# First full raw-engine version of the recommendation tower: per-field gather, two-layer compressed interaction with rotated field products, pooling and a three-layer top MLP

A Trainium2 kernel in raw Bass, reviewed for correctness before it was run.

## The reference

~~~python
import numpy as np
import jax
import jax.numpy as jnp
def _softmax(x, axis=-1):
    return jax.nn.softmax(x, axis=axis)
def _gelu(x):
    return jax.nn.gelu(x, approximate=True)
def _silu(x):
    return jax.nn.silu(x)
def _sigmoid(x):
    return jax.nn.sigmoid(x)
def _layernorm(x, axis=-1, eps=1e-05):
    m = jnp.mean(x, axis=axis, keepdims=True)
    v = jnp.var(x, axis=axis, keepdims=True)
    return (x - m) / jnp.sqrt(v + eps)
def _scatter_add(tgt, idx, src, axis=0):
    return tgt.at[idx].add(src)
def _segment_sum(src, seg, n):
    return jax.ops.segment_sum(src, seg, n)
kernel_name = 'mk_dlrm_tower_d1_rec_r8_a5d795'
def setup_inputs(seed: int=0):
    np.random.seed(seed)
    _w = jnp.asarray
    def _rec_inputs():
        import jax
        import jax.numpy as jnp
        _tk = jax.random.key(seed)
        dense_ctx = jax.random.normal(jax.random.fold_in(_tk, 190), (1024, 16), jnp.float32)
        ids = jnp.stack([jax.random.randint(jax.random.fold_in(_tk, 200 + f), (1024,), 0, v, jnp.int32) for f, v in enumerate([12500, 125000, 1250, 125000, 1000, 12500, 1000, 125000, 1000, 12500, 1250, 1250, 1250, 1000, 12500, 1000, 1000, 12500, 1000, 1250, 1000, 1250, 1250, 1250, 1000, 1000, 1000, 1250, 12500, 1000, 1250, 1250])], axis=1)
        tbl_0 = 0.05 * jax.random.normal(jax.random.fold_in(_tk, 500 + 0), (12500, 64), jnp.float32)
        tbl_1 = 0.05 * jax.random.normal(jax.random.fold_in(_tk, 500 + 1), (125000, 64), jnp.float32)
        tbl_2 = 0.05 * jax.random.normal(jax.random.fold_in(_tk, 500 + 2), (1250, 64), jnp.float32)
        tbl_3 = 0.05 * jax.random.normal(jax.random.fold_in(_tk, 500 + 3), (125000, 64), jnp.float32)
        tbl_4 = 0.05 * jax.random.normal(jax.random.fold_in(_tk, 500 + 4), (1000, 64), jnp.float32)
        tbl_5 = 0.05 * jax.random.normal(jax.random.fold_in(_tk, 500 + 5), (12500, 64), jnp.float32)
        tbl_6 = 0.05 * jax.random.normal(jax.random.fold_in(_tk, 500 + 6), (1000, 64), jnp.float32)
        tbl_7 = 0.05 * jax.random.normal(jax.random.fold_in(_tk, 500 + 7), (125000, 64), jnp.float32)
        tbl_8 = 0.05 * jax.random.normal(jax.random.fold_in(_tk, 500 + 8), (1000, 64), jnp.float32)
        tbl_9 = 0.05 * jax.random.normal(jax.random.fold_in(_tk, 500 + 9), (12500, 64), jnp.float32)
        tbl_10 = 0.05 * jax.random.normal(jax.random.fold_in(_tk, 500 + 10), (1250, 64), jnp.float32)
        tbl_11 = 0.05 * jax.random.normal(jax.random.fold_in(_tk, 500 + 11), (1250, 64), jnp.float32)
        tbl_12 = 0.05 * jax.random.normal(jax.random.fold_in(_tk, 500 + 12), (1250, 64), jnp.float32)
        tbl_13 = 0.05 * jax.random.normal(jax.random.fold_in(_tk, 500 + 13), (1000, 64), jnp.float32)
        tbl_14 = 0.05 * jax.random.normal(jax.random.fold_in(_tk, 500 + 14), (12500, 64), jnp.float32)
        tbl_15 = 0.05 * jax.random.normal(jax.random.fold_in(_tk, 500 + 15), (1000, 64), jnp.float32)
        tbl_16 = 0.05 * jax.random.normal(jax.random.fold_in(_tk, 500 + 16), (1000, 64), jnp.float32)
        tbl_17 = 0.05 * jax.random.normal(jax.random.fold_in(_tk, 500 + 17), (12500, 64), jnp.float32)
        tbl_18 = 0.05 * jax.random.normal(jax.random.fold_in(_tk, 500 + 18), (1000, 64), jnp.float32)
        tbl_19 = 0.05 * jax.random.normal(jax.random.fold_in(_tk, 500 + 19), (1250, 64), jnp.float32)
        tbl_20 = 0.05 * jax.random.normal(jax.random.fold_in(_tk, 500 + 20), (1000, 64), jnp.float32)
        tbl_21 = 0.05 * jax.random.normal(jax.random.fold_in(_tk, 500 + 21), (1250, 64), jnp.float32)
        tbl_22 = 0.05 * jax.random.normal(jax.random.fold_in(_tk, 500 + 22), (1250, 64), jnp.float32)
        tbl_23 = 0.05 * jax.random.normal(jax.random.fold_in(_tk, 500 + 23), (1250, 64), jnp.float32)
        tbl_24 = 0.05 * jax.random.normal(jax.random.fold_in(_tk, 500 + 24), (1000, 64), jnp.float32)
        tbl_25 = 0.05 * jax.random.normal(jax.random.fold_in(_tk, 500 + 25), (1000, 64), jnp.float32)
        tbl_26 = 0.05 * jax.random.normal(jax.random.fold_in(_tk, 500 + 26), (1000, 64), jnp.float32)
        tbl_27 = 0.05 * jax.random.normal(jax.random.fold_in(_tk, 500 + 27), (1250, 64), jnp.float32)
        tbl_28 = 0.05 * jax.random.normal(jax.random.fold_in(_tk, 500 + 28), (12500, 64), jnp.float32)
        tbl_29 = 0.05 * jax.random.normal(jax.random.fold_in(_tk, 500 + 29), (1000, 64), jnp.float32)
        tbl_30 = 0.05 * jax.random.normal(jax.random.fold_in(_tk, 500 + 30), (1250, 64), jnp.float32)
        tbl_31 = 0.05 * jax.random.normal(jax.random.fold_in(_tk, 500 + 31), (1250, 64), jnp.float32)
        _rk = jax.random.fold_in(_tk, 7)
        W_top1 = 0.0693375 * jax.random.normal(jax.random.fold_in(_tk, 801), (208, 512), jnp.float32)
        W_top2 = 0.0441942 * jax.random.normal(jax.random.fold_in(_tk, 802), (512, 256), jnp.float32)
        W_top3 = 0.0625 * jax.random.normal(jax.random.fold_in(_tk, 803), (256, 1), jnp.float32)
        b_top1 = jnp.zeros((512,), jnp.float32)
        b_top2 = jnp.zeros((256,), jnp.float32)
        return (dense_ctx, ids, tbl_0, tbl_1, tbl_2, tbl_3, tbl_4, tbl_5, tbl_6, tbl_7, tbl_8, tbl_9, tbl_10, tbl_11, tbl_12, tbl_13, tbl_14, tbl_15, tbl_16, tbl_17, tbl_18, tbl_19, tbl_20, tbl_21, tbl_22, tbl_23, tbl_24, tbl_25, tbl_26, tbl_27, tbl_28, tbl_29, tbl_30, tbl_31, W_top1, b_top1, W_top2, b_top2, W_top3)
    dense_ctx, ids, tbl_0, tbl_1, tbl_2, tbl_3, tbl_4, tbl_5, tbl_6, tbl_7, tbl_8, tbl_9, tbl_10, tbl_11, tbl_12, tbl_13, tbl_14, tbl_15, tbl_16, tbl_17, tbl_18, tbl_19, tbl_20, tbl_21, tbl_22, tbl_23, tbl_24, tbl_25, tbl_26, tbl_27, tbl_28, tbl_29, tbl_30, tbl_31, W_top1, b_top1, W_top2, b_top2, W_top3 = _rec_inputs()
    def _L0_rec_setup():
        import jax, jax.numpy as jnp
        import numpy as np
        B, F, D = (256, 32, 64)
        LAYER_SIZE = (128, 128)
        def _cin_layer(h, x0, W, b):
            bsz, H, d = h.shape
            M = x0.shape[1]
            z = jnp.einsum('bhd,bmd->bhmd', h, x0).reshape(bsz, H * M, d)
            out = jnp.einsum('bcd,oc->bod', z, W) + b[None, :, None]
            return jax.nn.relu(out)
        key = jax.random.key(seed)
        k1, k2, k3 = jax.random.split(key, 3)
        inputs = jax.random.normal(k1, (B, F, D), dtype=jnp.float32)
        W0 = jax.random.normal(k2, (LAYER_SIZE[0], F * F), dtype=jnp.float32) * 0.03
        b0 = jnp.zeros((LAYER_SIZE[0],), dtype=jnp.float32)
        W1 = jax.random.normal(k3, (LAYER_SIZE[1], LAYER_SIZE[0] // 2 * F), dtype=jnp.float32) * 0.03
        b1 = jnp.zeros((LAYER_SIZE[1],), dtype=jnp.float32)
        return {'inputs': inputs, 'W0': W0, 'b0': b0, 'W1': W1, 'b1': b1}
    _L0_rec_all = _L0_rec_setup()
    _L0_rec_in = {k: v for k, v in _L0_rec_all.items() if k in ('W0', 'b0', 'W1', 'b1')}
    del _L0_rec_all
    return {'dense_ctx': dense_ctx, 'ids': ids, 'tbl_0': tbl_0, 'tbl_1': tbl_1, 'tbl_2': tbl_2, 'tbl_3': tbl_3, 'tbl_4': tbl_4, 'tbl_5': tbl_5, 'tbl_6': tbl_6, 'tbl_7': tbl_7, 'tbl_8': tbl_8, 'tbl_9': tbl_9, 'tbl_10': tbl_10, 'tbl_11': tbl_11, 'tbl_12': tbl_12, 'tbl_13': tbl_13, 'tbl_14': tbl_14, 'tbl_15': tbl_15, 'tbl_16': tbl_16, 'tbl_17': tbl_17, 'tbl_18': tbl_18, 'tbl_19': tbl_19, 'tbl_20': tbl_20, 'tbl_21': tbl_21, 'tbl_22': tbl_22, 'tbl_23': tbl_23, 'tbl_24': tbl_24, 'tbl_25': tbl_25, 'tbl_26': tbl_26, 'tbl_27': tbl_27, 'tbl_28': tbl_28, 'tbl_29': tbl_29, 'tbl_30': tbl_30, 'tbl_31': tbl_31, 'W_top1': W_top1, 'b_top1': b_top1, 'W_top2': W_top2, 'b_top2': b_top2, 'W_top3': W_top3, 'L0_rec_W0': _L0_rec_in['W0'], 'L0_rec_b0': _L0_rec_in['b0'], 'L0_rec_W1': _L0_rec_in['W1'], 'L0_rec_b1': _L0_rec_in['b1']}
def reference(dense_ctx, ids, tbl_0, tbl_1, tbl_2, tbl_3, tbl_4, tbl_5, tbl_6, tbl_7, tbl_8, tbl_9, tbl_10, tbl_11, tbl_12, tbl_13, tbl_14, tbl_15, tbl_16, tbl_17, tbl_18, tbl_19, tbl_20, tbl_21, tbl_22, tbl_23, tbl_24, tbl_25, tbl_26, tbl_27, tbl_28, tbl_29, tbl_30, tbl_31, W_top1, b_top1, W_top2, b_top2, W_top3, L0_rec_W0, L0_rec_b0, L0_rec_W1, L0_rec_b1):
    import jax
    import jax.numpy as jnp
    def _L0_rec_ref(inputs, W0, b0, W1, b1):
        import jax, jax.numpy as jnp
        import numpy as np
        B, F, D = (256, 32, 64)
        LAYER_SIZE = (128, 128)
        def _cin_layer(h, x0, W, b):
            bsz, H, d = h.shape
            M = x0.shape[1]
            z = jnp.einsum('bhd,bmd->bhmd', h, x0).reshape(bsz, H * M, d)
            out = jnp.einsum('bcd,oc->bod', z, W) + b[None, :, None]
            return jax.nn.relu(out)
        out0 = _cin_layer(inputs, inputs, W0, b0)
        half = LAYER_SIZE[0] // 2
        next_hidden = out0[:, :half, :]
        direct0 = out0[:, half:, :]
        direct1 = _cin_layer(next_hidden, inputs, W1, b1)
        result = jnp.concatenate([direct0, direct1], axis=1)
        return jnp.sum(result, axis=-1)
    e = jnp.stack([tbl_0[ids[:, 0]], tbl_1[ids[:, 1]], tbl_2[ids[:, 2]], tbl_3[ids[:, 3]], tbl_4[ids[:, 4]], tbl_5[ids[:, 5]], tbl_6[ids[:, 6]], tbl_7[ids[:, 7]], tbl_8[ids[:, 8]], tbl_9[ids[:, 9]], tbl_10[ids[:, 10]], tbl_11[ids[:, 11]], tbl_12[ids[:, 12]], tbl_13[ids[:, 13]], tbl_14[ids[:, 14]], tbl_15[ids[:, 15]], tbl_16[ids[:, 16]], tbl_17[ids[:, 17]], tbl_18[ids[:, 18]], tbl_19[ids[:, 19]], tbl_20[ids[:, 20]], tbl_21[ids[:, 21]], tbl_22[ids[:, 22]], tbl_23[ids[:, 23]], tbl_24[ids[:, 24]], tbl_25[ids[:, 25]], tbl_26[ids[:, 26]], tbl_27[ids[:, 27]], tbl_28[ids[:, 28]], tbl_29[ids[:, 29]], tbl_30[ids[:, 30]], tbl_31[ids[:, 31]]], axis=1)
    z = _L0_rec_ref(e, L0_rec_W0, L0_rec_b0, L0_rec_W1, L0_rec_b1)
    z = z.reshape(z.shape[0], -1)
    h = jnp.concatenate([z, dense_ctx], axis=1)
    h = jnp.maximum(h @ W_top1 + b_top1, 0.0)
    h = jnp.maximum(h @ W_top2 + b_top2, 0.0)
    y = h @ W_top3
    return y
_drawn_inputs = setup_inputs
def setup_inputs(seed=0):
    import zlib
    import numpy as np
    out = dict(_drawn_inputs(seed))
    spreads = {'b_top1': (0.0, 2.0),
     'b_top2': (0.0, 2.0),
     'L0_rec_b0': (0.0, 0.1),
     'L0_rec_b1': (0.0, 0.605)}
    factors = {'tbl_0': 8.0,
     'tbl_1': 8.0,
     'tbl_2': 8.0,
     'tbl_3': 8.0,
     'tbl_4': 8.0,
     'tbl_5': 8.0,
     'tbl_6': 8.0,
     'tbl_7': 8.0,
     'tbl_8': 8.0,
     'tbl_9': 8.0,
     'tbl_10': 8.0,
     'tbl_11': 8.0,
     'tbl_12': 8.0,
     'tbl_13': 8.0,
     'tbl_14': 8.0,
     'tbl_15': 8.0,
     'tbl_16': 8.0,
     'tbl_17': 8.0,
     'tbl_18': 8.0,
     'tbl_19': 8.0,
     'tbl_20': 8.0,
     'tbl_21': 8.0,
     'tbl_22': 8.0,
     'tbl_23': 8.0,
     'tbl_24': 8.0,
     'tbl_25': 8.0,
     'tbl_26': 8.0,
     'tbl_27': 8.0,
     'tbl_28': 8.0,
     'tbl_29': 8.0,
     'tbl_30': 8.0,
     'tbl_31': 8.0,
     'L0_rec_W0': 8.0,
     'L0_rec_W1': 7.944,
     'dense_ctx': 21.377}
    for name, (base, spread) in spreads.items():
        noise = np.random.default_rng([zlib.crc32(name.encode()), seed]).standard_normal(out[name].shape)
        drawn = base * np.exp(spread * noise) if base else spread * noise
        out[name] = jnp.asarray(drawn.astype(out[name].dtype))
    for name, factor in factors.items():
        out[name] = (out[name] * factor).astype(out[name].dtype)
    return out
~~~

## The kernel

A first version; none has passed the check yet.

The kernel gathers 32 embedding fields for 16 samples at a time, spills them to a DRAM scratch `xs`, and reloads them as a replicated base tile and four rotated tiles, so that each vector product forms many field pairs at once. Layer 0 uses the symmetry of its pairs (direct plus mirrored weights, the diagonal halved), and layer 1 multiplies the replicated hidden rows with the same rotated tiles. Inputs, hidden rows, activations and layer-1 accumulators are double-buffered over 64 batches, and products pass through a five-slot ring from VectorE to TensorE. The pooled sums stay in SBUF and feed the top MLP at the end.

~~~python
import concourse.bass as bass
from concourse import mybir
from contextlib import ExitStack
VOCABS = [12500, 125000, 1250, 125000, 1000, 12500, 1000, 125000, 1000, 12500, 1250, 1250, 1250, 1000, 12500, 1000,
          1000, 12500, 1000, 1250, 1000, 1250, 1250, 1250, 1000, 1000, 1000, 1250, 12500, 1000, 1250, 1250]
P = 128
B = 1024
F = 32
D = 64
O = 128
HID = 64
CTX = 16
T1 = 512
T2 = 256
BS = 16
N = BS * D
NB = B // BS
BANK = 512
HALVES = N // BANK
R = 4
NT = 4
NHT = 4
UNIT = 2
RING = 5
U0 = NT // UNIT
U1 = NHT * NT // UNIT
US = U0 + U1
HALFTURN = F // 2
def build_tower(nc, table, ids, field_row, half_scale, w0_direct, w0_mirror, w0h_direct, w0h_mirror, w1,
                b0, b1, dense, wtop1, btop1, wtop2, btop2, wtop3, out):
    fp32 = mybir.dt.float32
    i32 = mybir.dt.int32
    ALU = mybir.AluOpType
    ACT = mybir.ActivationFunctionType
    AX = mybir.AxisListType.X
    ctx = ExitStack()
    with ctx:
        def sb(name, shape, dt=fp32):
            return ctx.enter_context(nc.sbuf_tensor(name, shape, dt))
        def pb(name, shape):
            return ctx.enter_context(nc.psum_tensor(name, shape, fp32))
        def sem(name):
            return ctx.enter_context(nc.semaphore(name))
        xs = nc.dram_tensor("xs", [NB, F + HALFTURN, N], fp32).ap()
        ids_sb = sb("ids_sb", [P, NB * 4], i32)
        row_of_field = sb("row_of_field", [P, 1], i32)
        rows = sb("rows", [P, NB * 4], i32)
        idx_now = [sb(f"idx_now{g}", [P, 4], i32) for g in range(2)]
        gathered = [sb(f"gathered{g}", [P, 4 * D]) for g in range(2)]
        base = [sb(f"base{b}", [P, 1, N]) for b in range(2)]
        rot = [sb(f"rot{b}", [P, NT, N]) for b in range(2)]
        lo_half = [sb(f"lo_half{b}", [HALFTURN, N]) for b in range(2)]
        hi_half = [sb(f"hi_half{b}", [HALFTURN, N]) for b in range(2)]
        hid = [sb(f"hid{b}", [P, NHT, N]) for b in range(2)]
        prods = sb("prods", [P, RING * UNIT, N])
        prod = [prods[:, u * UNIT:(u + 1) * UNIT, :] for u in range(RING)]
        prod_half = sb("prod_half", [HALFTURN, N])
        act0 = [sb(f"act0_{b}", [P, N]) for b in range(2)]
        act1 = [sb(f"act1_{b}", [P, N]) for b in range(2)]
        w0_sb = sb("w0_sb", [P, NT, O])
        w0m_sb = sb("w0m_sb", [P, NT, O])
        w0h_sb = sb("w0h_sb", [HALFTURN, O])
        w0hm_sb = sb("w0hm_sb", [HALFTURN, O])
        half_sb = sb("half_sb", [P, 1])
        w1_sb = sb("w1_sb", [P, NHT * NT, O])
        b0_sb = sb("b0_sb", [O, 1])
        b1_sb = sb("b1_sb", [O, 1])
        pooled0 = sb("pooled0", [P, B])
        pooled1 = sb("pooled1", [P, B])
        wt1a = sb("wt1a", [P, T1])
        wt1b = sb("wt1b", [P, T1])
        bt1 = sb("bt1", [P, T1 // P])
        wt2 = sb("wt2", [P, T1 // P, T2])
        bt2 = sb("bt2", [P, T2 // P])
        wt3 = sb("wt3", [P, T2 // P])
        top1 = prods[:, 0:T1 // P, :]
        top2 = prods[:, T1 // P:(T1 + T2) // P, :]
        y_sb = prods[0:1, (T1 + T2) // P, :]
        out0 = pb("out0", [O, N])
        out1 = [pb(f"out1_{b}", [O, N]) for b in range(2)]
        acc3 = pb("acc3", [P, 2, BANK])
        tops = [acc3[:, 0, :], acc3[:, 1, :]]
        ids_in = sem("ids_in")
        rows_ready = sem("rows_ready")
        idx_ready = sem("idx_ready")
        gather_done = [sem(f"gather_done{g}") for g in range(2)]
        store_done = [sem(f"store_done{g}") for g in range(2)]
        w0_in = sem("w0_in")
        w1_in = sem("w1_in")
        wtop_in = sem("wtop_in")
        w0_summed = sem("w0_summed")
        w0_ready = sem("w0_ready")
        zeroed = sem("zeroed")
        x_loaded = [sem(f"x_loaded{b}") for b in range(2)]
        hid_loaded = [sem(f"hid_loaded{b}") for b in range(2)]
        prod_ready = sem("prod_ready")
        prod_used = sem("prod_used")
        half_ready = sem("half_ready")
        half_used = sem("half_used")
        act0_ready = sem("act0_ready")
        act1_ready = sem("act1_ready")
        pooled0_done = sem("pooled0_done")
        pooled1_done = sem("pooled1_done")
        top_ready = sem("top_ready")
        top_read = sem("top_read")
        y_ready = sem("y_ready")
        y_out = sem("y_out")
        X_DMAS = 1 + NT + 2
        HID_DMAS = 6
        block = ctx.enter_context(nc.Block())
        def wait(eng, s, value):
            if not isinstance(value, int) or value > 0:
                eng.wait_ge(s, value)
        @block.sync
        def _(sp):
            sp.dma_start(ids_sb[:, :], ids).then_inc(ids_in, 16)
            sp.dma_start(row_of_field[:, :], field_row).then_inc(ids_in, 16)
            for dst, src in ((w0_sb, w0_direct), (w0m_sb, w0_mirror)):
                sp.dma_start(dst[:, :, :], src).then_inc(w0_in, 16)
            for dst, src in ((w0h_sb, w0h_direct), (w0hm_sb, w0h_mirror), (half_sb, half_scale), (b0_sb, b0)):
                sp.dma_start(dst[:, :], src).then_inc(w0_in, 16)
            def store(k, g, nth):
                sp.wait_ge(gather_done[g], nth * 64)
                lower = xs[k, 0:F, :].rearrange("m (b c) -> (m b) c", c=4 * D)
                upper = xs[k, F:F + HALFTURN, :].rearrange("m (b c) -> (m b) c", c=4 * D)
                sp.dma_start(lower, gathered[g][:, :]).then_inc(store_done[g], 16)
                sp.dma_start(upper, gathered[g][0:HALFTURN * 4, :]).then_inc(store_done[g], 16)
            def load(k, b, nth):
                wait(sp, prod_ready, (k - 1) * US - US + U0)
                wait(sp, half_ready, k - 1)
                sp.wait_ge(store_done[b], nth * 32)
                tile = xs[k, 0:F, :]
                row = N
                for r in range(1):
                    src = bass.AP(tensor=tile.tensor, offset=tile.offset, ap=[[row, F], [0, R], [1, N]])
                    sp.dma_start(base[b][:, 0, :], src).then_inc(x_loaded[b], 16)
                for t in range(NT):
                    first = xs[k, R * t:F, :]
                    src = bass.AP(tensor=first.tensor, offset=first.offset, ap=[[row, F], [row, R], [1, N]])
                    sp.dma_start(rot[b][:, t, :], src).then_inc(x_loaded[b], 16)
                sp.dma_start(lo_half[b][:, :], xs[k, 0:HALFTURN, :]).then_inc(x_loaded[b], 16)
                sp.dma_start(hi_half[b][:, :], xs[k, HALFTURN:F, :]).then_inc(x_loaded[b], 16)
            store(0, 0, 1)
            load(0, 0, 1)
            sp.dma_start(w1_sb[:, :, :], w1).then_inc(w1_in, 16)
            sp.dma_start(b1_sb[:, :], b1).then_inc(w1_in, 16)
            store(1, 1, 1)
            load(1, 1, 1)
            sp.wait_ge(zeroed, 1)
            sp.dma_start(pooled0[0:CTX, :], dense).then_inc(wtop_in, 16)
            sp.dma_start(wt1a[0:CTX, :], wtop1[HID + O:HID + O + CTX, :]).then_inc(wtop_in, 16)
            sp.dma_start(wt1a[HID:P, :], wtop1[0:HID, :]).then_inc(wtop_in, 16)
            sp.dma_start(wt1b[:, :], wtop1[HID:HID + O, :]).then_inc(wtop_in, 16)
            sp.dma_start(bt1[:, :], btop1).then_inc(wtop_in, 16)
            sp.dma_start(wt2[:, :, :], wtop2).then_inc(wtop_in, 16)
            sp.dma_start(bt2[:, :], btop2).then_inc(wtop_in, 16)
            sp.dma_start(wt3[:, :], wtop3).then_inc(wtop_in, 16)
            store(2, 0, 2)
            with sp.Fori(1, NB // 2 - 1) as j:
                load(j * 2, 0, j + 1)
                store(j * 2 + 1, 1, j + 1)
                load(j * 2 + 1, 1, j + 1)
                store(j * 2 + 2, 0, j + 2)
            load(NB - 2, 0, NB // 2)
            store(NB - 1, 1, NB // 2)
            load(NB - 1, 1, NB // 2)
            sp.wait_ge(y_ready, 2)
            sp.dma_start(out, y_sb[:, :]).then_inc(y_out, 16)
            sp.wait_ge(y_out, 16)
        @block.gpsimd
        def _(pool):
            pool.wait_ge(ids_in, 32)
            nc.gpsimd.tensor_tensor(rows[:, :], ids_sb[:, :], row_of_field[:, 0:1].to_broadcast([P, NB * 4]),
                                    ALU.add).then_inc(rows_ready, 1)
            def gather(k, g, before):
                wait(pool, store_done[g], before * 32)
                pool.wait_ge(rows_ready, 1)
                nc.gpsimd.tensor_copy(idx_now[g][:, :], rows[:, bass.ds(k * 4, 4)]).then_inc(idx_ready, 1)
                pool.wait_ge(idx_ready, k + 1)
                for s in range(4):
                    nc.gpsimd.indirect_dma_start(
                        out=gathered[g][:, s * D:(s + 1) * D], out_offset=None, in_=table,
                        in_offset=bass.IndirectOffsetOnAxis(ap=idx_now[g][:, s:s + 1], axis=0),
                    ).then_inc(gather_done[g], 16)
            gather(0, 0, 0)
            gather(1, 1, 0)
            with pool.Fori(1, NB // 2) as j:
                gather(j * 2, 0, j)
                gather(j * 2 + 1, 1, j)
        @block.vector
        def _(dve):
            dve.wait_ge(w0_in, 16 * 6)
            nc.vector.tensor_tensor(w0_sb[:, :, :], w0_sb[:, :, :], w0m_sb[:, :, :], ALU.add).then_inc(w0_summed, 1)
            nc.vector.tensor_tensor(w0h_sb[:, :], w0h_sb[:, :], w0hm_sb[:, :], ALU.add).then_inc(w0_ready, 1)
            dve.wait_ge(w0_summed, 1)
            nc.vector.tensor_scalar(w0_sb[:, 0, :], w0_sb[:, 0, :], half_sb[:, 0:1], None,
                                    ALU.mult).then_inc(w0_ready, 1)
            nc.vector.memset(pooled0[:, :], 0.0)
            nc.vector.memset(wt1a[:, :], 0.0).then_inc(zeroed, 1)
            def unit(index, slot, factor, t):
                wait(dve, prod_used, index - RING + 1)
                nc.vector.tensor_tensor(prod[slot][:, :, :], t, factor.to_broadcast([P, UNIT, N]),
                                        ALU.mult).then_inc(prod_ready, 1)
            def layer0(k, b, nth, index, slot):
                dve.wait_ge(x_loaded[b], nth * X_DMAS * 16)
                wait(dve, half_used, k)
                nc.vector.tensor_tensor(prod_half[:, :], lo_half[b][:, :], hi_half[b][:, :],
                                        ALU.mult).then_inc(half_ready, 1)
                for u in range(U0):
                    unit(index + u, (slot + u) % RING, base[b][:, 0:1, :], rot[b][:, UNIT * u:UNIT * (u + 1), :])
            def layer1(b, first, last, index, slot):
                for u in range(first, last):
                    h, tu = u // (NT // UNIT), u % (NT // UNIT)
                    unit(index + u - first, (slot + u - first) % RING, hid[b][:, h:h + 1, :],
                         rot[b][:, UNIT * tu:UNIT * (tu + 1), :])
            def pool0(k, b):
                dve.wait_ge(act0_ready, k + 1)
                nc.vector.tensor_reduce(pooled0[HID:P, bass.ds(k * BS, BS)],
                                        act0[b][HID:P, :].rearrange("p (s d) -> p s d", d=D), axis=AX,
                                        op=ALU.add).then_inc(pooled0_done, 1)
            def pool1(k, b):
                dve.wait_ge(act1_ready, k + 1)
                nc.vector.tensor_reduce(pooled1[:, bass.ds(k * BS, BS)],
                                        act1[b][:, :].rearrange("p (s d) -> p s d", d=D), axis=AX,
                                        op=ALU.add).then_inc(pooled1_done, 1)
            def step(k, b, nth, more=True, back=True):
                index = k * US + U0
                dve.wait_ge(hid_loaded[b], nth * HID_DMAS * 16)
                layer1(b, 0, U1 // 2, index, U0 % RING)
                if back:
                    pool1(k - 1, 1 - b)
                pool0(k, b)
                if more:
                    layer0(k + 1, 1 - b, nth + b, index + U1 // 2, (U0 + U1 // 2) % RING)
                    layer1(b, U1 // 2, U1, index + U1 // 2 + U0, (U0 + U1 // 2 + U0) % RING)
                else:
                    layer1(b, U1 // 2, U1, index + U1 // 2, (U0 + U1 // 2) % RING)
            layer0(0, 0, 1, 0, 0)
            step(0, 0, 1, back=False)
            step(1, 1, 1)
            with dve.Fori(1, NB // 2 - 1) as j:
                step(j * 2, 0, j + 1)
                step(j * 2 + 1, 1, j + 1)
            step(NB - 2, 0, NB // 2)
            step(NB - 1, 1, NB // 2, more=False)
            pool1(NB - 1, 1)
        @block.tensor
        def _(pe):
            def unit(index, slot, acc, weights, first, last):
                pe.wait_ge(prod_ready, index + 1)
                for t in range(UNIT):
                    for h in range(HALVES):
                        mm = nc.tensor.matmul(acc[:, h * BANK:(h + 1) * BANK], weights[:, t, :],
                                              prod[slot][:, t, h * BANK:(h + 1) * BANK],
                                              start=first and t == 0, stop=last and t == UNIT - 1)
                mm.then_inc(prod_used, 1)
            def layer0(k, index, slot):
                pe.wait_ge(half_ready, k + 1)
                wait(pe, act0_ready, k)
                for h in range(HALVES):
                    mm = nc.tensor.matmul(out0[:, h * BANK:(h + 1) * BANK], w0h_sb[:, :],
                                          prod_half[:, h * BANK:(h + 1) * BANK], start=True, stop=False)
                mm.then_inc(half_used, 1)
                for u in range(U0):
                    unit(index + u, (slot + u) % RING, out0, w0_sb[:, UNIT * u:UNIT * (u + 1), :],
                              False, u == U0 - 1)
            def layer1(b, first, last, index, slot):
                for u in range(first, last):
                    unit(index + u - first, (slot + u - first) % RING, out1[b],
                              w1_sb[:, UNIT * u:UNIT * (u + 1), :], u == 0, u == U1 - 1)
            def step(k, b, more=True):
                index = k * US + U0
                wait(pe, act1_ready, k - 1)
                layer1(b, 0, U1 // 2, index, U0 % RING)
                if more:
                    layer0(k + 1, index + U1 // 2, (U0 + U1 // 2) % RING)
                    layer1(b, U1 // 2, U1, index + U1 // 2 + U0, (U0 + U1 // 2 + U0) % RING)
                else:
                    layer1(b, U1 // 2, U1, index + U1 // 2, (U0 + U1 // 2) % RING)
            pe.wait_ge(w0_ready, 2)
            layer0(0, 0, 0)
            pe.wait_ge(w1_in, 32)
            step(0, 0)
            step(1, 1)
            with pe.Fori(1, NB // 2 - 1) as j:
                step(j * 2, 0)
                step(j * 2 + 1, 1)
            step(NB - 2, 0)
            step(NB - 1, 1, more=False)
            pe.wait_ge(wtop_in, 16 * 8)
            pe.wait_ge(pooled0_done, NB)
            pe.wait_ge(pooled1_done, NB)
            n = 0
            def group(terms, rows_):
                nonlocal n
                if n >= 2:
                    pe.wait_ge(top_read, n - 1)
                for c, (w, x) in enumerate(terms):
                    mm = nc.tensor.matmul(tops[n % 2][0:rows_, :], w, x, start=c == 0, stop=c == len(terms) - 1)
                mm.then_inc(top_ready, 1)
                n += 1
            for s in range(2):
                cols = slice(s * BANK, (s + 1) * BANK)
                for m in range(T1 // P):
                    group([(wt1a[:, m * P:(m + 1) * P], pooled0[:, cols]),
                           (wt1b[:, m * P:(m + 1) * P], pooled1[:, cols])], P)
            for s in range(2):
                cols = slice(s * BANK, (s + 1) * BANK)
                pe.wait_ge(top_read, (s + 1) * (T1 // P))
                for m in range(T2 // P):
                    group([(wt2[:, c, m * P:(m + 1) * P], top1[:, c, cols]) for c in range(T1 // P)], P)
            for s in range(2):
                cols = slice(s * BANK, (s + 1) * BANK)
                pe.wait_ge(top_read, 2 * (T1 // P) + (s + 1) * (T2 // P))
                group([(wt3[:, c:c + 1], top2[:, c, cols]) for c in range(T2 // P)], 1)
        @block.scalar
        def _(act):
            def relu0(k, b, nth):
                act.wait_ge(prod_used, U0 if isinstance(k, int) and k == 0 else k * US - U1 // 2 + U0)
                wait(act, pooled0_done, k - 1)
                if not (isinstance(nth, int) and nth == 1):
                    act.wait_ge(hid_loaded[b], (nth - 1) * HID_DMAS * 16)
                nc.scalar.activation(act0[b][:, :], out0[:, :], ACT.Relu, bias=b0_sb[:, 0:1]).then_inc(act0_ready, 1)
                act.wait_ge(act0_ready, k + 1)
                wait(act, prod_ready, (k - 1) * US + U0)
                for h in range(NHT):
                    s, q = h // 2, h % 2
                    for dst, src, rows_ in (((0, 0, F),) if q == 0 else
                                            ((0, HALFTURN, HALFTURN), (HALFTURN, 0, HALFTURN))):
                        rows_sb = act0[b][F * s + src:F * s + src + rows_, :]
                        part = rows_sb.ap[0][0]
                        act.dma_start(
                            hid[b][R * dst:R * (dst + rows_), h, :],
                            bass.AP(tensor=rows_sb.tensor, offset=rows_sb.offset, ap=[[part, rows_], [0, R], [1, N]]),
                        ).then_inc(hid_loaded[b], 16)
            def relu1(k, b, last=False):
                act.wait_ge(prod_used, k * US + U0 + (U1 if last else US))
                wait(act, pooled1_done, k - 1)
                nc.scalar.activation(act1[b][:, :], out1[b][:, :], ACT.Relu, bias=b1_sb[:, 0:1]).then_inc(act1_ready, 1)
            act.wait_ge(w0_in, 16 * 6)
            relu0(0, 0, 1)
            act.wait_ge(w1_in, 32)
            relu0(1, 1, 1)
            relu1(0, 0)
            relu0(2, 0, 2)
            relu1(1, 1)
            with act.Fori(1, NB // 2 - 1) as j:
                relu0(j * 2 + 1, 1, j + 1)
                relu1(j * 2, 0)
                relu0(j * 2 + 2, 0, j + 2)
                relu1(j * 2 + 1, 1)
            relu0(NB - 1, 1, NB // 2)
            relu1(NB - 2, 0)
            relu1(NB - 1, 1, last=True)
            act.wait_ge(wtop_in, 16 * 8)
            n = 0
            for layer, dst, bias, tiles in ((1, top1, bt1, T1 // P), (2, top2, bt2, T2 // P)):
                for s in range(2):
                    for m in range(tiles):
                        act.wait_ge(top_ready, n + 1)
                        nc.scalar.activation(dst[:, m, s * BANK:(s + 1) * BANK], tops[n % 2], ACT.Relu,
                                             bias=bias[:, m:m + 1]).then_inc(top_read, 1)
                        n += 1
            for s in range(2):
                act.wait_ge(top_ready, n + 1)
                nc.scalar.copy(y_sb[0:1, s * BANK:(s + 1) * BANK], tops[n % 2][0:1, :]).then_inc(y_ready, 1)
                n += 1
def kernel(**inputs):
    import numpy as np
    import concourse.bacc as bacc
    from concourse.bass_utils import run_bass_kernel_spmd
    f32 = np.dtype("float32")
    i32 = np.dtype("int32")
    a = {name: np.asarray(value) for name, value in inputs.items()}
    p = np.arange(P)
    i, r = p // R, p % R
    starts = np.concatenate([[0], np.cumsum(VOCABS)[:-1]]).astype(i32)
    field_row = starts[i].reshape(P, 1)
    half_scale = np.where(r == 0, 0.5, 1.0).astype(f32).reshape(P, 1)
    t = np.arange(NT)
    field = (i[:, None] + R * t[None, :] + r[:, None]) % F
    first = np.repeat(i[:, None], NT, axis=1)
    hq = np.arange(NHT)
    hidden = F * (hq // 2)[None, :] + (i[:, None] + HALFTURN * (hq % 2)[None, :]) % F
    chunk = hidden[:, :, None] * F + field[:, None, :]
    ih = np.arange(HALFTURN)
    ids = a["ids"].reshape(NB, 4, 4, F).transpose(3, 1, 0, 2).reshape(P, NB * 4)
    W0T = a["L0_rec_W0"].T
    W1T = a["L0_rec_W1"].T
    arrays = {
        "table": np.concatenate([a[f"tbl_{f}"] for f in range(F)], axis=0),
        "ids": ids,
        "field_row": field_row,
        "half_scale": half_scale,
        "w0_direct": W0T[first * F + field],
        "w0_mirror": W0T[field * F + first],
        "w0h_direct": W0T[ih * F + ih + HALFTURN],
        "w0h_mirror": W0T[(ih + HALFTURN) * F + ih],
        "w1": W1T[chunk].reshape(P, NHT * NT, O),
        "b0": a["L0_rec_b0"].reshape(O, 1),
        "b1": a["L0_rec_b1"].reshape(O, 1),
        "dense": a["dense_ctx"].T,
        "wtop1": a["W_top1"],
        "btop1": a["b_top1"].reshape(T1 // P, P).T,
        "wtop2": a["W_top2"].reshape(T1 // P, P, T2).transpose(1, 0, 2),
        "btop2": a["b_top2"].reshape(T2 // P, P).T,
        "wtop3": a["W_top3"].reshape(T2 // P, P).T,
    }
    arrays = {name: np.ascontiguousarray(v) for name, v in arrays.items()}
    nc = bacc.Bacc("TRN2", target_bir_lowering=False, num_devices=1)
    aps = {name: nc.dram_tensor(name, v.shape, mybir.dt.from_np(v.dtype), kind="ExternalInput").ap()
           for name, v in arrays.items()}
    y = nc.dram_tensor("y", (1, B), mybir.dt.from_np(f32), kind="ExternalOutput").ap()
    build_tower(nc, out=y, **aps)
    res = run_bass_kernel_spmd(nc, [arrays], core_ids=[0])
    return res.results[0]["y"].reshape(B, 1)
~~~

## The check

The check is the build for the chip, then a run in the instruction-level simulator with its race detector on. The run must end, and the outputs must be finite and agree with the reference within bounds. The ways it can end:

A. it passes
B. a data race: two accesses to the same memory (SBUF, PSUM or DRAM) that nothing orders, a PSUM bank conflict among them
C. a semaphore race: a wait that different increments can meet, or an increment or clear that is not ordered with a wait and can change what the wait sees
D. deadlock or hang: instructions wait on each other for ever, whether the build finds the cycle, the simulator stops, or the run times out
E. NaN or inf turns up in an output or on the way
F. wrong values: finite, but they differ from the reference by more than the check allows
G. a read of memory that was never written or still holds another tile's data, or an access out of bounds
H. the build refuses the kernel: no space, an operand or instruction that the hardware rules do not allow, or a check of the builder such as low-precision accumulation
I. the chip stops the program with an error

## The review, before the run

**Space.** SBUF adds up to roughly 185 KB per partition, which fits. PSUM is `out0` 2 banks, `out1` 4 and `acc3` 2, exactly 8.

**Product ring.** Unit indices are 0–1 for layer 0 of batch 0. Step k then covers `k*US+U0` up to `(k+1)*US+U0-1`. `wait(dve, prod_used, index - RING + 1)` protects each slot. Since US = 10 is a multiple of 5, the slots match on both engines, including the `more=False` tail. Safe.

**PSUM.**
- `out0` is rewritten only after `act0_ready >= k`.
- `out1[b]` is rewritten only after `act1_ready >= k-1`.
- Each accumulation group owns its bank, with `start` on the first matmul in each half.
- `acc3` alternates under `top_read >= n-1`. The final groups need 11 and 12, and 12 increments arrive. Safe.

**ScalarE.**
- Layer 0 of batch k ends at unit count 10k-2, and `k * US - U1 // 2 + U0` gives 10k-2.
- `relu1` waits for `(k+1)*US+U0`, the end of step k.
- `hid[b]` is overwritten only after `prod_ready >= (k - 1) * US + U0`, the end of step k-2.
- Six DMAs per batch match `HID_DMAS`. Safe.

**Gather and scratch.**
- `gathered[g]` is refilled after `store_done[g] >= before*32`, and stored after `nth*64`.
- `idx_now[g]` is covered by the same chain.
- `xs` is read only after its two stores complete.
- Row indices reach at most 12+31+3 = 46 of 48. Safe.

**Input tiles, the least trusted place.** `load(k, b, nth)` overwrites `base[b]`, `rot[b]`, `lo_half[b]` and `hi_half[b]`, last used by batch k-2.
- The half tiles are read once in `layer0(k-2)`, and `half_ready >= k-1` covers them.
- `base[b]` is also read only in `layer0(k-2)`, which is finished by the awaited count.
- `rot[b]` is read again by all eight layer-1 units of step k-2. The last of them brings `prod_ready` to `(k-1)*US+U0`.

The guard is `wait(sp, prod_ready, (k - 1) * US - US + U0)`, which is `(k-2)*US+U0`. That is the count at which step k-2 begins.

For k = 2 it waits for 2. The layer-1 units reading `rot[0]` for batch 0 are 2–5 and 8–11, so 12 is required. For k = 3 it waits for 12, while step 1 reads `rot[1]` until 22. The loop keeps the same shortfall of ten for every later batch.

No other wait closes the gap. `half_ready >= 1` is met when `layer0(0)` starts. `store_done[0] >= 64` depends only on the gather and store chain. `zeroed` precedes all products. Nothing VectorE signals after unit 1 is awaited by the sync engine before the `rot[0]` DMAs of batch 2.

Meanwhile VectorE is still held by `hid_loaded[0]`, which needs layer 0's matmuls, the ReLU and six DMAs. The overwrite can therefore land before or during the batch-0 layer-1 products. This is an unordered DMA write against VectorE reads. Without a detector it would also give wrong values. `relu0` guards `hid`, which is read by the same eight units, with the correct expression.

**Semaphores and progress.** `x_loaded[b]` gets 7×16 per load, matching `X_DMAS`. `half_ready` shows that the earlier wait passed before new increments. The VectorE and TensorE loops cover steps 2–61 with 0, 1, 62 and 63 outside. No cycle was found.

**Top MLP and layout.** The zeroed rows of `pooled0` and `wt1a`, the weight slices 0:64, 64:192 and 192:208, and the mirror weights with the half scale all agree with the reference. `top1`, `top2` and `y_sb` reuse `prods` only after the last matmul that reads it.

**Smaller doubts.** The replicated DMA sources have three dims against a two-dim destination, which the builder might refuse. The `pooled0` memset relies on in-order VectorE completion for `zeroed`.

A 1%, B 91%, C 1%, D 1%, E 0.5%, F 2%, G 0.5%, H 2.5%, I 0.5%.

Forecast: B

## The result

The version failed with a data race.

~~~text
RaceCondition: Single-core race (core 0)
READ(rot0) without proper synchronization with prior op WRITE(rot0) that updates x_loaded0 to 144, but this READ only waited on x_loaded0 >= 112. The prior op is SDMA packets on HWDGE queue of SP (qSPDynamicHW) engines 0,1,2,3,4,5,6,7,8,9,10,11,12,13,14,15 (#39 on engine 0).
Prior Instruction I-121 :  SP DMACopy out=[dt.float32@rot0_set:[[4096, 128], [1, 1], [1, 1024]], R64[SP_bcreg0_lo:SP_bcreg0_hi]] in=[dt.float32@xs_set:R[SP_tmp_118][[1024, 32], [1024, 4], [1, 1024]], R64[SP_bcreg0_lo:SP_bcreg0_hi]] queue=qSPDynamicHW mode=Copy oob_is_err=True cce_op=AluOpType.bypass single_packet=False ant_dge_precooked=False  update:S[x_loaded0]+=16
Current Instruction I-340 : DVE TensorTensor wait:S[hid_loaded0]>=96 out=[dt.float32@prods_set+4096:[[10240, 128], [1, 2048]]] in=[dt.float32@rot0_set:[[4096, 128], [1, 2048]], dt.float32@hid0_set:[[4096, 128], [0, 2], [1, 1024]]] op=AluOpType.mult  update:S[prod_ready]++1
~~~

## The repair

A later version passed the same check. Against the failing version:

~~~diff
--- before.py
+++ after.py
@@ -126,7 +126,7 @@
                 sp.dma_start(lower, gathered[g][:, :]).then_inc(store_done[g], 16)
                 sp.dma_start(upper, gathered[g][0:HALFTURN * 4, :]).then_inc(store_done[g], 16)
             def load(k, b, nth):
-                wait(sp, prod_ready, (k - 1) * US - US + U0)
+                wait(sp, prod_ready, (k - 1) * US + U0)
                 wait(sp, half_ready, k - 1)
                 sp.wait_ge(store_done[b], nth * 32)
                 tile = xs[k, 0:F, :]
@@ -172,21 +172,30 @@
             pool.wait_ge(ids_in, 32)
             nc.gpsimd.tensor_tensor(rows[:, :], ids_sb[:, :], row_of_field[:, 0:1].to_broadcast([P, NB * 4]),
                                     ALU.add).then_inc(rows_ready, 1)
-            def gather(k, g, before):
+            def pick(k, g):
+                nc.gpsimd.tensor_copy(idx_now[g][:, :], rows[:, bass.ds(k * 4, 4)]).then_inc(idx_ready, 1)
+            def gather(k, g, before, more=True):
                 wait(pool, store_done[g], before * 32)
-                pool.wait_ge(rows_ready, 1)
-                nc.gpsimd.tensor_copy(idx_now[g][:, :], rows[:, bass.ds(k * 4, 4)]).then_inc(idx_ready, 1)
-                pool.wait_ge(idx_ready, k + 1)
+                if more:
+                    wait(pool, gather_done[1 - g], (before + g) * 64)
+                    pool.wait_ge(idx_ready, k + 1)
+                    pick(k + 1, 1 - g)
+                else:
+                    pool.wait_ge(idx_ready, k + 1)
                 for s in range(4):
                     nc.gpsimd.indirect_dma_start(
                         out=gathered[g][:, s * D:(s + 1) * D], out_offset=None, in_=table,
                         in_offset=bass.IndirectOffsetOnAxis(ap=idx_now[g][:, s:s + 1], axis=0),
                     ).then_inc(gather_done[g], 16)
+            pool.wait_ge(rows_ready, 1)
+            pick(0, 0)
             gather(0, 0, 0)
             gather(1, 1, 0)
-            with pool.Fori(1, NB // 2) as j:
+            with pool.Fori(1, NB // 2 - 1) as j:
                 gather(j * 2, 0, j)
                 gather(j * 2 + 1, 1, j)
+            gather(NB - 2, 0, NB // 2 - 1)
+            gather(NB - 1, 1, NB // 2 - 1, more=False)
         @block.vector
         def _(dve):
             dve.wait_ge(w0_in, 16 * 6)
~~~

## Which parts matter

Each of these was run through the same check:

- only the part of the repair at lines 129 to 129 (from `wait(sp, prod_ready, (k - 1) * US - US + U0)`) of the failing version: passed the check
- only the part of the repair at lines 175 to 179 (from `def gather(k, g, before):`) of the failing version: was refused by the build ("IndexError: For AP AP { tensor: Py(0x7f2d5edfcae0), offset: Int(0), ap: BoxedI64Pairs([[256, 128], [1, 256]]), const_val: None, runtime_checks: RuntimeChecks(None), dep_tracking_offset: None }, index DynSlice(start=RuntimeValue(val=BinaryOp(left=RuntimeValue(val=BinaryOp(left=RuntimeValue(val=BinaryOp(left=RuntimeValue(val=RegisterHandles(handles=(RegisterHandle(name="Pool_Pool___fori_266_i_snap_269", engine=Pool),)), min_val=1, max_val=31, guaranteed_mod_val=0, out_of_modulus=1), right=RuntimeValue(val=2, min_val=2, max_val=2, guaranteed_mod_val=0, out_")

## Why

**The fault.** `load` refills `base[b]`, `rot[b]`, `lo_half[b]` and `hi_half[b]` for batch k, over the contents of batch k-2. Its guard is `wait(sp, prod_ready, (k - 1) * US - US + U0)`. With US = 10 and U0 = 2 this is `(k-2)*10 + 2`, the count at which step k-2 begins.

Layer 0 has finished with `base` and the half tiles by then. However, `layer1` in step k-2 still reads `rot[b]` through `rot[b][:, UNIT * tu:UNIT * (tu + 1), :]` in all eight of its units. The last of those units brings `prod_ready` to `(k-1)*10 + 2`, so the guard is ten products short.

**Arithmetic of the message.** Each load adds 7 × 16 = 112 to `x_loaded0`. After batch 0 the count is 112. Batch 2's `base[0]` DMA brings it to 128, and its first `rot[0]` DMA (t = 0) brings it to 144. That is the reported write, I-121, with 128 partitions of 1024 elements. It is issued once `prod_ready` is 2, `half_ready` is 1 and `store_done[0]` is 64.

The reported read waits for `hid_loaded0 >= 96`, which is 1 × 6 × 16 and so belongs to `step(0, 0, 1, back=False)`. It writes `prods` at element offset 4096, which is ring slot 2, and it reads `hid0` at h = 0. This is unit 2, the first layer-1 unit of batch 0. VectorE had waited only for batch 0's 112 on `x_loaded0`, and nothing orders this read before batch 2's DMA. The tool names `rot0` and not `base0` because `base[0]` has no batch-0 reader after unit 1.

**The repair.** `wait(sp, prod_ready, (k - 1) * US + U0)` waits for 12 when k = 2 and 22 when k = 3, and keeps that relation in every later trip. The increments ride on the VectorE products themselves. Reaching the count therefore means that all layer-1 reads of step k-2 are complete before the refill is issued. This cures the ordering fault and does not merely silence the check. The one-line part was run alone and passed.

A side effect is that `load(1, 1, 1)`, whose old value was negative and was skipped, now waits for 2. Those two products need the `w0_in` loads and batch 0's load, all queued earlier on the sync engine, so no cycle arises.

**What has nothing to do with it.** The gather rewrite (`pick`, the `more` flag, the shortened pool loop) fetches the index columns one batch ahead. It touches neither `rot` nor the guard.

Its part at lines 175 to 179, run alone, was refused by the build with an IndexError. The code explains this: with the loop still `pool.Fori(1, NB // 2)`, j reaches 31. `gather(j * 2 + 1, 1, j)` then calls `pick(64, 0)`, which asks for columns 256 to 259 of a 256-column `rows`. That refusal says nothing about the race. The full repair avoids it by ending the loop earlier and passing `more=False` last.

**Not settled.** No run shows how far the outputs would have been off had the check not stopped. No run shows whether the gather rewrite changes speed.

## On a chip

It could do harm: the DMA page of the Trainium skill says that DMA engines do not wait on semaphores and that any wait happens on the issuing sequencer, so with the short guard nothing holds the refill back until the layer-1 reads are done. Batch 0's products could then use batch 2's embeddings and give wrong values with no error. This rests on that page and the code; no chip run is shown, and how often the overwrite wins depends on timing.

## The review in hindsight

The review was right in both cause and letter. The deciding step was to list every reader of each refilled buffer separately: `base` and the half tiles end with layer 0, while "`rot[b]` is read again by all eight layer-1 units of step k-2". It then put numbers on the guard ("For k = 2 it waits for 2", 12 required) and showed that `half_ready`, `store_done` and `zeroed` do not close the gap. The tool's message matches: batch 2's first `rot[0]` DMA against batch 0's first layer-1 unit.

Comparing it with the `hid` guard in `relu0`, which uses `(k - 1) * US + U0`, also pointed at the expression the repair adopted.

One sentence is firmer than its evidence. "Without a detector it would also give wrong values" depends on timing and was not run.

The doubts about the replicated DMA shapes and the `pooled0` memset came to nothing in this check, since the version with line 129 alone repaired builds and passes with both unchanged.

## What to carry to other kernels

When one wait guards the refill of several buffers, find the last reader of each buffer and check the awaited count against the latest of them. Here a count that was right for the tiles read only in layer 0 was ten products short for the rotated tiles, which layer 1 reads again. Put the first reused batch into the formula and compare it with the count reached when the last reading unit has signalled, which is its index plus one when units are counted from zero. Where a sibling buffer has the same last reader, compare the two bounds and account for any difference.
